# A change to a kernel

A Trainium2 kernel in Tile for eight cores. Each change is traced through the code before it is run; then its result is given, and at the end why.

## The inputs

From the reference program:

~~~python
kernel_name = 'mk_adj_resnorm_d4_adj_r2_f84c0d'
~~~

The reference program's inputs, by name, type and shape, before any split over the cores:

~~~text
x: bfloat16 [4096, 128]
adj: bfloat16 [4096, 4096]
L0_gnn_w_global: bfloat16 [1]
L0_gnn_w_local: bfloat16 [4096]
L0_gnn_W_agg: bfloat16 [128, 128]
L1_gnn_H_v: bfloat16 [128, 1]
L2_gnn_W1: bfloat16 [128, 16]
L2_gnn_W2: bfloat16 [16, 128, 128]
L2_gnn_b: bfloat16 [16, 128]
L3_gnn_W: bfloat16 [128, 128]
L3_gnn_b: bfloat16 [128]
~~~

## The kernel

This version passes the check below.

~~~python
import concourse.bass as bass
from concourse import mybir
from concourse.masks import make_identity
AF = mybir.ActivationFunctionType
OP = mybir.AluOpType
AX = mybir.AxisListType
ET = mybir.EngineType
BF = mybir.dt.bfloat16
F32 = mybir.dt.float32
I32 = mybir.dt.int32
EPS = 1e-5
RING = ("core_a", "core_b", "hbm")
SUM_LO, SUM_HI = 0.007, 8000.0
POOL_MUL = ((0, 1, 2), (0, 1, 2))
DVE_MUL = ((), (3, 4))
SPLIT_Z = (0, 1, 2, 3, 4)
GATHER = "R p q f -> S p R q f"
def input_shard_spec():
    return {"adj": (RING, None), "L0_gnn_w_local": (RING,)}
def kernel(tc, ins, outs):
    nc = tc.nc
    pid = nc.sync.partition_id()
    with tc.sbuf_pool(name="const", bufs=1) as cp, tc.sbuf_pool(name="work", bufs=1) as wk, \
            tc.psum_pool(name="psum", bufs=1) as pp:
        with tc.manual_schedule():
            body(tc, nc, pid, ins, outs, cp, wk, pp)
def body(tc, nc, pid, ins, outs, cp, wk, pp):
    x, adj, out = ins["x"], ins["adj"], outs[0]
    act, dve, pool, pe, sp = nc.scalar, nc.vector, nc.gpsimd, nc.tensor, nc.sync
    A = cp.tile([128, 8, 4, 512], BF, name="A")
    AT = cp.tile([128, 32, 512], BF, name="AT")
    MK = cp.tile([128, 2, 32, 256], BF, name="MK")
    ZE = cp.tile([128, 2, 32, 256], BF, name="ZE")
    xs = cp.tile([128, 16, 2, 128], BF, name="xs")
    xo = cp.tile([128, 4, 128], BF, name="xo")
    sc_all = cp.tile([128, 2, 8, 2], F32, name="sc_all")
    x1_all = cp.tile([128, 2, 8, 2, 129], BF, name="x1_all")
    z_all = cp.tile([128, 2, 8, 2, 129], BF, name="z_all")
    def as_rows(t):
        return t[:].rearrange("p h r q f -> p (h r q f)")[:, 0:4096].rearrange(
            "p (h r q f) -> p h r q f", h=2, r=8, q=2)
    x3_all, o_all = as_rows(x1_all), as_rows(z_all)
    scf32 = ZE[:, 1].rearrange("p t i -> p (t i)").bitcast(F32)
    base = scf32[:, 2048:2560].rearrange("p (b f) -> p b f", b=4)
    sB = scf32[:, 2560:3072]
    wagg = cp.tile([128, 128], BF, name="wagg")
    w1 = cp.tile([128, 16], BF, name="w1")
    w2 = cp.tile([128, 16, 128], BF, name="w2")
    b2 = cp.tile([16, 128], BF, name="b2")
    w3 = cp.tile([128, 128], BF, name="w3")
    hb = cp.tile([128, 128], BF, name="hb")
    b3 = cp.tile([128, 128], BF, name="b3")
    wl = cp.tile([128, 4], BF, name="wl")
    wg = cp.tile([128, 1], BF, name="wg")
    def bank(i, shape, dt, name):
        return pp.tile(shape, dt, name=name, tag=f"b{i}")
    def blocks(h):
        return (2 * h, 2 * h + 1)
    def cols(h):
        return slice(256 * h, 256 * h + 256)
    xr = x.rearrange("(u p q) f -> p u q f", u=16, q=2)
    ar = adj.rearrange("(h p q) j -> p h q j", h=2, q=2)
    def load_a(r, c0=0, c1=512):
        for h in range(2):
            eng = act if h and r == 0 else sp
            eng.dma_start(out=A[:, r, 2 * h:2 * h + 2, c0:c1], in_=ar[:, h, :, 512 * r + c0:512 * r + c1])
    def load_x(u0, u1):
        sp.dma_start(out=xs[:, u0:u1], in_=xr[:, u0:u1])
    load_a(0, 0, 256)
    load_a(0, 256, 512)
    act.preload_act_table_set("natural_log_exp_and_others")
    load_a(1)
    load_x(0, 4)
    sp.dma_start(out=wl[:].rearrange("p (h q) -> p h q", h=2),
                 in_=ins["L0_gnn_w_local"].rearrange("(h p q) -> p h q", h=2, q=2))
    sp.dma_start(out=wg[:], in_=ins["L0_gnn_w_global"][:].partition_broadcast(128))
    load_a(2)
    load_x(4, 8)
    load_a(3)
    load_x(8, 12)
    load_a(4)
    load_x(12, 16)
    load_a(5)
    load_a(6)
    load_a(7)
    sp.dma_start(out=xo[:].rearrange("p (h q) f -> p h q f", h=2),
                 in_=x[bass.ds(pid * 512, 512), :].rearrange("(h p q) f -> p h q f", h=2, q=2))
    sp.dma_start(out=wagg[:], in_=ins["L0_gnn_W_agg"][:, :])
    sp.dma_start(out=hb[:], in_=ins["L1_gnn_H_v"][:, :].rearrange("f o -> (o f)").partition_broadcast(128))
    sp.dma_start(out=w3[:], in_=ins["L3_gnn_W"][:, :])
    sp.dma_start(out=w1[:], in_=ins["L2_gnn_W1"][:, :])
    sp.dma_start(out=b2[:], in_=ins["L2_gnn_b"][:, :])
    sp.dma_start(out=b3[:], in_=ins["L3_gnn_b"][:].partition_broadcast(128))
    sp.dma_start(out=w2[:], in_=ins["L2_gnn_W2"].rearrange("k c f -> c k f"))
    idb = cp.tile([128, 128], BF, name="idb")
    idf = cp.tile([128, 128], F32, name="idf")
    ones = cp.tile([128, 128], F32, name="ones")
    ones_b = cp.tile([128, 1], BF, name="ones_b")
    epst = cp.tile([128, 1], F32, name="epst")
    x1b = wk.tile([128, 4, 129], BF, name="x1b")
    zb = wk.tile([128, 4, 129], BF, name="zb")
    dve.memset(ZE[:, 0, 0:2], 0.0)
    dve.memset(ones[:], 1.0)
    dve.memset(epst[:], EPS)
    make_identity(nc, idb[:])
    make_identity(nc, idf[:])
    pool.memset(ones_b[:], 1.0)
    pool.memset(x1b[:, :, 128:129], 1.0)
    pool.memset(zb[:, :, 128:129], 1.0)
    def keep_clock(n, i, src):
        warm = bank(i, [128, 512], F32, "warm")
        for _ in range(n):
            pe.matmul(warm[:], lhsT=src[:, 0:128], rhs=src, start=True, stop=True)
    keep_clock(5, 1, ZE[:, 0, 0:2, :].rearrange("p t i -> p (t i)"))
    with tc.collective(replica_groups=[list(range(8))], sems=10,
                       shared_outs=[sc_all[:], x1_all[:], z_all[:]]) as cc:
        sems = iter(cc.sems)
        def send(dst, src, pat=GATHER):
            sem = next(sems)
            inc = cc.remote_dma_broadcast_einops(dst, src, remote_sem=sem, repeat=pat)
            return lambda: cc.wait_inc(sem, inc, acquire=[dst])
        def ln_stats(y, bs, name):
            n = len(bs)
            st = wk.tile([128, n, 6], F32, name=name + "st")
            mv = wk.tile([128, n, 2], F32, name=name + "mv")
            rs = wk.tile([128, n], F32, name=name + "rs")
            nm = wk.tile([128, n], F32, name=name + "nm")
            for i, b in enumerate(bs):
                dve.bn_stats(st[:, i], y[:, b])
            for i in range(n):
                dve.bn_aggr(mv[:, i], st[:, i])
            return mv, rs, nm
        def ln_rstd(mv, rs):
            act.activation(rs[:], mv[:, :, 1], AF.Ln, bias=epst[:, 0:1])
            act.activation(rs[:], rs[:], AF.Exp, scale=-0.5)
        def ln_shift(mv, rs, nm):
            dve.scalar_tensor_tensor(nm[:], mv[:, :, 0], -1.0, rs[:], OP.mult, OP.mult)
        def ln_apply(dst, y, bs, rs, nm, engines):
            for i, b in enumerate(bs):
                e = engines[i]
                if e == "a":
                    act.activation(dst(b), y[:, b], AF.Identity, scale=rs[:, i:i + 1], bias=nm[:, i:i + 1])
                else:
                    eng = dve if e == "v" else pool
                    eng.tensor_scalar(dst(b), y[:, b], rs[:, i:i + 1], nm[:, i:i + 1], OP.mult, OP.add)
        sg = wk.tile([128, 5], F32, name="sg")
        s = wk.tile([128, 4], F32, name="s")
        s2 = wk.tile([128, 4], F32, name="s2")
        hc = wk.tile([128, 128], F32, name="hc")
        hm = wk.tile([128, 1], F32, name="hm")
        gb = wk.tile([128, 512], BF, name="gb")
        w3T = wk.tile([128, 128], BF, name="w3T")
        y = wk.tile([128, 4, 128], F32, name="y")
        g_ps = bank(0, [128, 512], F32, "g_ps")
        def slots(u):
            t = 16 * (u % 2) + 2 * (u // 2)
            return slice(t, t + 2)
        def transposes(u):
            p = bank(4 + u % 4, [128, 2, 4, 128], BF, "tp")
            for q in range(2):
                for b in range(4):
                    pe.transpose(p[:, q, b, :], A[:, u // 2, b, 256 * (u % 2) + q:256 * (u % 2) + 256:2], idb[:])
            dst = AT[:, slots(u)].rearrange("p k (b i) -> p k b i", b=4)
            if u < 15:
                act.copy(dst, p[:])
            else:
                act.copy(dst[:, 0], p[:, 0])
                dve.tensor_copy(dst[:, 1], p[:, 1])
        def layer0(u):
            for q in range(2):
                pe.matmul(g_ps[:], lhsT=xs[:, u, q, :], rhs=AT[:, slots(u)][:, q, :],
                          start=(u == 0 and q == 0), stop=(u == 15 and q == 1))
        def mask(u):
            grp = slots(u).start // 4
            for h in range(2):
                mk, at = MK[:, h, slots(u)], AT[:, slots(u), cols(h)]
                if grp in POOL_MUL[h] + DVE_MUL[h]:
                    dve.tensor_scalar(mk, at, 0.0, None, OP.not_equal)
                else:
                    dve.tensor_scalar(mk, at, 0.0, -1.0, OP.is_equal, OP.mult)
        for u in range(16):
            transposes(u)
            if u >= 2:
                layer0(u - 2)
            if 2 <= u <= 14:
                mask(u - 2)
            if u == 5:
                dve.tensor_scalar(sg[:, 0:4], wl[:], -1.0, 87.0, OP.mult, OP.min)
                dve.tensor_scalar(sg[:, 4:5], wg[:], -1.0, 87.0, OP.mult, OP.min)
            if u == 7:
                act.activation(sg[:], sg[:], AF.Exp)
            if u == 8:
                dve.tensor_scalar(sg[:], sg[:], 1.0, None, OP.add)
                dve.reciprocal(sg[:], sg[:])
                dve.tensor_scalar(s[:], sg[:, 0:4], sg[:, 4:5], None, OP.mult)
                dve.tensor_scalar(s2[:], s[:], -1.0, 2.0, OP.mult, OP.add)
            if u == 10:
                ps = bank(1, [128, 512], F32, "ps")
                for b in range(4):
                    pe.transpose(ps[:, 128 * b:128 * b + 128], s[:, b:b + 1].to_broadcast([128, 128]), idf[:])
            if u == 11:
                act.copy(sB, ps[:])
        for b in range(4):
            pool.tensor_scalar(base[:, b], xo[:, b], s2[:, b:b + 1], 0.0, OP.mult, OP.add)
        layer0(14)
        layer0(15)
        x1f = wk.tile([128, 4, 128], F32, name="x1f")
        sco = wk.tile([128, 4], F32, name="sco")
        junk = wk.tile([128, 4, 128], BF, name="junk")
        sraw = wk.tile([128, 4], F32, name="sraw")
        pa = [bank(1 + h, [128, 2, 128], F32, f"pa{h}") for h in range(2)]
        scf = sc_all[:].rearrange("p h r q -> p (h r q)")
        def gate(h):
            dve.tensor_tensor(gb[:, cols(h)], g_ps[:, cols(h)], sB[:, cols(h)], OP.mult)
            for q in range(2):
                b = 2 * h + q
                pe.matmul(pa[h][:, q], lhsT=gb[:, b * 128:(b + 1) * 128], rhs=wagg[:],
                          start=(q == 0), stop=True, skip_group_check=True)
        def stats0(h):
            dve.scalar_tensor_tensor(y[:, 2 * h:2 * h + 2], pa[h][:], 0.0, base[:, 2 * h:2 * h + 2], OP.max, OP.add)
            return ln_stats(y, blocks(h), f"l0{h}")
        def scores(h, mv, rs):
            ln_rstd(mv, rs)
            for b in blocks(h):
                dve.tensor_tensor_reduce(junk[:, b], y[:, b], hc[:], 1.0, 0.0, OP.mult, OP.add, sraw[:, b:b + 1])
            dve.tensor_tensor(sco[:, 2 * h:2 * h + 2], sraw[:, 2 * h:2 * h + 2], rs[:], OP.mult)
            return send(sc_all[:, h], sco[:, 2 * h:2 * h + 2], "R p q -> S p R q")
        def rows1(h, mv, rs, nm, engines):
            ln_shift(mv, rs, nm)
            ln_apply(lambda b: x1b[:, b, 0:128], y, blocks(h), rs, nm, engines)
            return send(x1_all[:, h], x1b[:, 2 * h:2 * h + 2])
        def logits(h, g):
            for t in range(4 * g, 4 * g + 4):
                at = AT[:, t].rearrange("p (h i) -> p h i", h=2)
                if g in SPLIT_Z:
                    dve.tensor_scalar(ZE[:, h, t], at[:, h], scf[:, t:t + 1], 60.0, OP.mult, OP.min)
                elif h == 0:
                    dve.tensor_scalar(ZE[:, :, t], at, scf[:, t:t + 1], 60.0, OP.mult, OP.min)
        def exps(h, g):
            ze = ZE[:, h, 4 * g:4 * g + 4]
            act.activation(ze, ze, AF.Exp)
        def mul_mask(eng, h, g):
            ze = ZE[:, h, 4 * g:4 * g + 4]
            eng.tensor_tensor(ze, ze, MK[:, h, 4 * g:4 * g + 4], OP.mult)
        gate(0)
        gate(1)
        dve.tensor_reduce(hm[:], hb[:], AX.X, OP.add)
        dve.tensor_scalar(hm[:], hm[:], 1.0 / 128, None, OP.mult)
        dve.tensor_scalar(hc[:], hb[:], hm[:, 0:1], None, OP.subtract)
        tw = bank(3, [128, 128], BF, "tw")
        pe.transpose(tw[:], w3[:], idb[:])
        act.copy(w3T[:], tw[:])
        keep_clock(14, 4, AT[:, 0, :])
        ln0 = stats0(0)
        w_sc = [scores(0, *ln0[:2])]
        w_x1 = [rows1(0, *ln0, "va")]
        w_sc[0]()
        ln1 = stats0(1)
        logits(0, 0)
        w_sc.append(scores(1, *ln1[:2]))
        exps(0, 0)
        w_x1.append(rows1(1, *ln1, "vv"))
        w_x1[0]()
        w_sc[1]()
        w_x1[1]()
        for h, ln in enumerate((ln0, ln1)):
            ln_apply(lambda b: x1f[:, b], y, blocks(h), ln[1], ln[2], "pp")
        x2b = wk.tile([128, 4, 128], BF, name="x2b")
        x2f = wk.tile([128, 4, 128], F32, name="x2f")
        x3b = wk.tile([128, 4, 128], BF, name="x3b")
        x3f = x1f
        ob = wk.tile([128, 4, 128], BF, name="ob")
        y2 = wk.tile([128, 4, 128], F32, name="y2")
        y3 = y4 = y2
        rec = wk.tile([128, 4], F32, name="rec")
        nT = wk.tile([16, 512], BF, name="nT")
        x2T = wk.tile([128, 512], BF, name="x2T")
        yb = wk.tile([128, 512], BF, name="yb")
        base3 = wk.tile([128, 4, 128], F32, name="base3")
        rsum = wk.tile([128, 4], F32, name="rsum")
        okq = wk.tile([128, 2, 2], BF, name="okq")
        oki = wk.tile([1, 1], I32, name="oki")
        u_sb = wk.tile([128, 4, 4, 256], BF, name="u_sb")
        node = wk.tile([128, 2, 16], BF, name="node")
        x1v = x1_all[:].rearrange("p h r q f -> p (h r q) f")
        zv = z_all[:].rearrange("p h r q f -> p (h r q) f")
        x3v = x3_all.rearrange("p h r q f -> p (h r q) f")
        num = [bank(h, [128, 2, 256], F32, f"num{h}") for h in range(2)]
        started = set()
        def attend(src, h, gs, stop=False):
            for g in gs:
                for t in range(4 * g, 4 * g + 4):
                    for q in range(2):
                        pe.matmul(num[h][:, q, 0:129], lhsT=src[:, h, t, 128 * q:128 * q + 128], rhs=x1v[:, t, :],
                                  start=(h not in started), stop=(stop and g == gs[-1] and t % 4 == 3), skip_group_check=True)
                        started.add(h)
        def row_sums(h):
            rc, sm = rec[:, 2 * h:2 * h + 2], num[h][:, :, 128]
            dve.tensor_scalar(rc, sm, 1e-30, None, OP.max)
            dve.tensor_scalar(okq[:, h], sm, SUM_LO, None, OP.is_ge)
            dve.reciprocal(rc, rc)
            dve.scalar_tensor_tensor(okq[:, h], sm, SUM_HI, okq[:, h], OP.is_le, OP.mult)
        def count_ok(h):
            for q in range(2):
                pe.matmul(ck[:], lhsT=ones_b[:], rhs=okq[:, h, q:q + 1],
                          start=(h == 0 and q == 0), stop=(h == 1 and q == 1), skip_group_check=True)
        def residual1(h):
            for q in range(2):
                b = 2 * h + q
                dve.scalar_tensor_tensor(y2[:, b], num[h][:, q, 0:128], rec[:, b:b + 1], x1f[:, b], OP.mult, OP.add)
        def x2_t(h):
            tp = bank(3, [128, 256], BF, "tp2")
            for q in range(2):
                pe.transpose(tp[:, q * 128:(q + 1) * 128], x2b[:, 2 * h + q], idb[:])
            dve.tensor_copy(x2T[:, cols(h)], tp[:])
        def nodes(h):
            nd = bank(3, [128, 2, 16], F32, "nd")
            for q in range(2):
                c = 256 * h + 128 * q
                pe.matmul(nd[:, q], lhsT=x2T[:, c:c + 128], rhs=w1[:], start=(q == 0), stop=True, skip_group_check=True)
            dve.tensor_copy(node[:], nd[:])
        spreads = {}
        def spread(h, g):
            nb = spreads[h, g] = bank(4 + g % 3, [128, 4, 256], BF, "nb")
            for i in range(4):
                for q in range(2):
                    pe.transpose(nb[:, i, q * 128:(q + 1) * 128],
                                 node[:, q, 4 * g + i:4 * g + i + 1].to_broadcast([128, 128]), idb[:])
        def scale_x(h, g):
            dve.tensor_tensor(u_sb[:, g], spreads[h, g][:], x2T[:, cols(h)].unsqueeze(1).to_broadcast([128, 4, 256]), OP.mult)
        def contract(h, g, zp):
            for i in range(4):
                for q in range(2):
                    pe.matmul(zp[:, q], lhsT=u_sb[:, g, i, q * 128:(q + 1) * 128], rhs=w2[:, 4 * g + i],
                              start=(g == 0 and i == 0 and q == 0), stop=(g == 3 and i == 3), skip_group_check=True)
        def node_n(h):
            np_ = bank(3, [16, 256], F32, "np")
            pe.matmul(np_[:], lhsT=w1[:], rhs=x2T[:, cols(h)], start=True, stop=True)
            act.copy(nT[:, cols(h)], np_[:])
        mask(14)
        attend(MK, 0, [3])
        for g in range(1, 8):
            logits(0, g)
            exps(0, g)
            if g == 2:
                mask(13)
            if g == 3:
                mask(15)
        for g in POOL_MUL[0]:
            mul_mask(pool, 0, g)
        attend(MK, 0, [4, 5, 6])
        attend(ZE, 0, [0, 3])
        attend(MK, 0, [7])
        attend(ZE, 0, [4, 1, 5, 6, 2, 7], stop=True)
        for g in range(3):
            logits(1, g)
        ck = bank(2, [1, 1], F32, "ck")
        row_sums(0)
        residual1(0)
        ln0 = ln_stats(y2, blocks(0), "l10")
        attend(MK, 1, [5, 6, 7])
        count_ok(0)
        logits(1, 3)
        for g in (0, 1, 5):
            exps(1, g)
        ln_rstd(*ln0[:2])
        ln_shift(*ln0)
        ln_apply(lambda b: x2b[:, b], y2, blocks(0), *ln0[1:], "vv")
        logits(1, 4)
        for g in (3, 4, 2, 6, 7):
            exps(1, g)
        for g in POOL_MUL[1]:
            mul_mask(pool, 1, g)
        ln_apply(lambda b: x2f[:, b], y2, blocks(0), *ln0[1:], "pp")
        attend(ZE, 1, [5])
        x2_t(0)
        attend(ZE, 1, [0])
        nodes(0)
        mul_mask(dve, 1, 3)
        spread(0, 0)
        attend(ZE, 1, [3])
        spread(0, 1)
        mul_mask(dve, 1, 4)
        scale_x(0, 0)
        attend(ZE, 1, [4, 1])
        spread(0, 2)
        scale_x(0, 1)
        scale_x(0, 2)
        attend(ZE, 1, [6, 2, 7], stop=True)
        spread(0, 3)
        zp0 = bank(7, [128, 2, 128], F32, "zp0")
        for g in range(3):
            contract(0, g, zp0)
        row_sums(1)
        residual1(1)
        ln1 = ln_stats(y2, blocks(1), "l11")
        count_ok(1)
        scale_x(0, 3)
        dve.tensor_scalar(oki[:], ck[:], 511.5, None, OP.is_ge)
        contract(0, 3, zp0)
        ln_rstd(*ln1[:2])
        ln_shift(*ln1)
        ln_apply(lambda b: x2b[:, b], y2, blocks(1), *ln1[1:], "va")
        node_n(0)
        dve.tensor_copy(zb[:, 0:2, 0:128], zp0[:])
        ln_apply(lambda b: x2f[:, b], y2, blocks(1), *ln1[1:], "pp")
        ok = nc.values_load(oki[0:1, 0:1], engines=[ET.PE, ET.Activation, ET.DVE, ET.Pool, ET.SP], min_val=0, max_val=1)
        with tc.If(ok < 1):
            with tc.sbuf_pool(name="fb", bufs=1) as fb:
                mrow = fb.tile([128, 4], F32, name="mrow")
                dgt = fb.tile([128, 128], F32, name="dgt")
                rm = fb.tile([128, 4], F32, name="rm")
                ef = fb.tile([128, 4, 128], BF, name="ef")
                eT = fb.tile([128, 4, 128], BF, name="eT")
                xs32 = xs[:].rearrange("p u q f -> p (u q f)").bitcast(F32)
                acc = xs32[:, 0:516].rearrange("p (b f) -> p b f", b=4)
                zf = xs32[:, 516:1028].rearrange("p (b f) -> p b f", b=4)
                pen = xs32[:, 1028:1540].rearrange("p (b f) -> p b f", b=4)
                sP = bank(4, [128, 128], F32, "sP")
                tP = bank(5, [128, 4, 128], BF, "tP")
                oP = [bank(6 + h, [128, 2, 256], F32, f"oP{h}") for h in range(2)]
                A6 = A[:].rearrange("p r b (h c q) -> p r b h c q", h=2, q=2)
                def true_logits(r, b):
                    dve.tensor_scalar(dgt[:], idf[:], sc_all[:, b // 2, bass.ds(r, 1), b % 2], None, OP.mult)
                    pe.matmul(sP[:], lhsT=ones[:], rhs=dgt[:], start=True, stop=True)
                    a = A6[:, bass.ds(r, 1), :, b // 2, :, b % 2].rearrange("p r b c -> p (r b) c")
                    dve.tensor_scalar(pen, a, 0.0, -3e38, OP.is_equal, OP.mult)
                    for i in range(4):
                        dve.tensor_tensor(zf[:, i], a[:, i], sP[:], OP.mult)
                    dve.tensor_tensor(zf, zf, pen, OP.add)
                dve.memset(mrow[:], -1e38)
                dve.memset(acc, 0.0)
                with tc.For_i(0, 8, 1) as r:
                    for b in range(4):
                        true_logits(r, b)
                        dve.tensor_reduce(rm[:], zf, AX.X, OP.max)
                        dve.tensor_tensor(mrow[:], mrow[:], rm[:], OP.max)
                dve.tensor_scalar(mrow[:], mrow[:], -1.0, None, OP.mult)
                with tc.For_i(0, 8, 1) as r:
                    for b in range(4):
                        true_logits(r, b)
                        for i in range(4):
                            act.activation(ef[:, i], zf[:, i], AF.Exp, bias=mrow[:, i:i + 1])
                            pe.transpose(tP[:, i], ef[:, i], idb[:])
                        dve.tensor_copy(eT[:], tP[:])
                        xv = x1_all[:, b // 2, bass.ds(r, 1), b % 2, :].rearrange("p r f -> p (r f)")
                        for i in range(4):
                            pe.matmul(oP[i // 2][:, i % 2, 0:129], lhsT=eT[:, i], rhs=xv,
                                      start=(i % 2 == 0), stop=True, skip_group_check=True)
                        for h in range(2):
                            dve.tensor_tensor(acc[:, 2 * h:2 * h + 2], acc[:, 2 * h:2 * h + 2], oP[h][:, :, 0:129], OP.add)
                dve.tensor_scalar(mrow[:], acc[:, :, 128], 1e-30, None, OP.max)
                dve.reciprocal(mrow[:], mrow[:])
                for i in range(4):
                    dve.scalar_tensor_tensor(y2[:, i], acc[:, i, 0:128], mrow[:, i:i + 1], x1f[:, i], OP.mult, OP.add)
                lnf = ln_stats(y2, (0, 1, 2, 3), "fb")
                ln_rstd(*lnf[:2])
                ln_shift(*lnf)
                ln_apply(lambda b: x2b[:, b], y2, (0, 1, 2, 3), *lnf[1:], "vvvv")
                ln_apply(lambda b: x2f[:, b], y2, (0, 1, 2, 3), *lnf[1:], "vvvv")
                x2_t(0)
                nodes(0)
                zpf = bank(7, [128, 2, 128], F32, "zpf")
                for g in range(4):
                    spread(0, g)
                    scale_x(0, g)
                    contract(0, g, zpf)
                node_n(0)
                dve.tensor_copy(zb[:, 0:2, 0:128], zpf[:])
        w_z = [send(z_all[:, 0], zb[:, 0:2])]
        x2_t(1)
        nodes(1)
        zp1 = bank(2, [128, 2, 128], F32, "zp1")
        acc2 = [bank(h, [128, 2, 256], F32, f"acc{h}") for h in range(2)]
        def node_bias(h):
            for q in range(2):
                b = 2 * h + q
                pe.matmul(acc2[h][:, q, 0:128], lhsT=nT[:, b * 128:(b + 1) * 128], rhs=b2[:],
                          start=(q == 0), stop=False, skip_group_check=True)
        def spmm2(ih, ts):
            for t in ts:
                for q in range(2):
                    b = 2 * ih + q
                    pe.matmul(acc2[ih][:, q, 0:129], lhsT=AT[:, t, b * 128:(b + 1) * 128], rhs=zv[:, t, :],
                              start=False, stop=(t == 31), skip_group_check=True)
        w_z[0]()
        node_bias(0)
        for g in range(3):
            spread(1, g)
            scale_x(1, g)
        spmm2(0, range(0, 2))
        spread(1, 3)
        scale_x(1, 3)
        contract(1, 0, zp1)
        spmm2(0, range(2, 4))
        contract(1, 1, zp1)
        spmm2(0, range(4, 6))
        node_n(1)
        contract(1, 2, zp1)
        spmm2(0, range(6, 8))
        contract(1, 3, zp1)
        dve.tensor_copy(zb[:, 2:4, 0:128], zp1[:])
        w_z.append(send(z_all[:, 1], zb[:, 2:4]))
        w_z[1]()
        node_bias(1)
        spmm2(0, range(8, 16))
        spmm2(1, range(16))
        spmm2(0, range(16, 32))
        spmm2(1, range(16, 32))
        w_x3 = []
        for h in range(2):
            dve.scalar_tensor_tensor(y3[:, 2 * h:2 * h + 2], acc2[h][:, :, 0:128], 0.0,
                                     x2f[:, 2 * h:2 * h + 2], OP.max, OP.add)
            ln = ln_stats(y3, blocks(h), f"l2{h}")
            ln_rstd(*ln[:2])
            ln_shift(*ln)
            ln_apply(lambda b: x3b[:, b], y3, blocks(h), *ln[1:], "va")
            w_x3.append(send(x3_all[:, h], x3b[:, 2 * h:2 * h + 2]))
            dve.tensor_copy(rsum[:, 2 * h:2 * h + 2], acc2[h][:, :, 128])
            ln_apply(lambda b: x3f[:, b], y3, blocks(h), *ln[1:], "pp")
        for w in w_x3:
            w()
        for b in range(4):
            dve.scalar_tensor_tensor(base3[:, b], b3[:], rsum[:, b:b + 1], x3f[:, b], OP.mult, OP.add)
        g3 = [bank(4 + h, [128, 256], F32, f"g3{h}") for h in range(2)]
        def spmm3(ih, ts):
            for t in ts:
                pe.matmul(g3[ih][:], lhsT=x3v[:, t, :], rhs=AT[:, t, cols(ih)], start=(t == 0), stop=(t == 31))
        spmm3(0, range(16))
        spmm3(1, range(16))
        spmm3(0, range(16, 32))
        outr = out.rearrange("(r h p q) f -> h p r q f", r=8, h=2, q=2)
        w_o = []
        for h in range(2):
            dve.tensor_copy(yb[:, cols(h)], g3[h][:])
            if h == 0:
                spmm3(1, range(16, 32))
            p4 = bank(6 + h, [128, 2, 128], F32, f"p4{h}")
            for q in range(2):
                b = 2 * h + q
                pe.matmul(p4[:, q], lhsT=yb[:, b * 128:(b + 1) * 128], rhs=w3T[:],
                          start=(q == 0), stop=True, skip_group_check=True)
            dve.tensor_tensor(y4[:, 2 * h:2 * h + 2], p4[:], base3[:, 2 * h:2 * h + 2], OP.add)
            ln = ln_stats(y4, blocks(h), f"l3{h}")
            ln_rstd(*ln[:2])
            ln_shift(*ln)
            ln_apply(lambda b: ob[:, b], y4, blocks(h), *ln[1:], "va")
            w_o.append(send(o_all[:, h], ob[:, 2 * h:2 * h + 2]))
        for h in range(2):
            w_o[h]()
            sp.dma_start(out=outr[h], in_=o_all[:, h])
~~~

## The check

Each version is built for the chip and then run in the instruction-level simulator with its race detector on. The run must end, and the outputs must be finite and agree with the reference within bounds. A version can fail by a data race, a semaphore race, a deadlock, NaN or inf, wrong values, a read of memory that it has not written, or a refusal by the build. The simulator fills memory that was never written with NaN and refuses most reads of bytes that still belong to an earlier tile. Tile gives a tile its slot at its first write; tiles of one tag take their slots in the order in which the code first writes them, while other ready work may be reordered; a deadlock over slots is found when the kernel is built.

## Change 1, to the kernel above

~~~diff
--- before.py
+++ after.py
@@ -11,8 +11,7 @@
 EPS = 1e-5
 RING = ("core_a", "core_b", "hbm")
 SUM_LO, SUM_HI = 0.007, 8000.0
-POOL_MUL = ((0, 1, 2), (0, 1, 2))
-DVE_MUL = ((), (3, 4))
+POOL_MUL = ((0, 1, 2), (5, 6, 7))
 SPLIT_Z = (0, 1, 2, 3, 4)
 GATHER = "R p q f -> S p R q f"
 def input_shard_spec():
@@ -174,7 +173,7 @@
             grp = slots(u).start // 4
             for h in range(2):
                 mk, at = MK[:, h, slots(u)], AT[:, slots(u), cols(h)]
-                if grp in POOL_MUL[h] + DVE_MUL[h]:
+                if grp in POOL_MUL[h]:
                     dve.tensor_scalar(mk, at, 0.0, None, OP.not_equal)
                 else:
                     dve.tensor_scalar(mk, at, 0.0, -1.0, OP.is_equal, OP.mult)
@@ -239,9 +238,9 @@
         def exps(h, g):
             ze = ZE[:, h, 4 * g:4 * g + 4]
             act.activation(ze, ze, AF.Exp)
-        def mul_mask(eng, h, g):
+        def mul_mask(h, g):
             ze = ZE[:, h, 4 * g:4 * g + 4]
-            eng.tensor_tensor(ze, ze, MK[:, h, 4 * g:4 * g + 4], OP.mult)
+            pool.tensor_tensor(ze, ze, MK[:, h, 4 * g:4 * g + 4], OP.mult)
         gate(0)
         gate(1)
         dve.tensor_reduce(hm[:], hb[:], AX.X, OP.add)
@@ -250,7 +249,7 @@
         tw = bank(3, [128, 128], BF, "tw")
         pe.transpose(tw[:], w3[:], idb[:])
         act.copy(w3T[:], tw[:])
-        keep_clock(14, 4, AT[:, 0, :])
+        keep_clock(21, 4, AT[:, 0, :])
         ln0 = stats0(0)
         w_sc = [scores(0, *ln0[:2])]
         w_x1 = [rows1(0, *ln0, "va")]
@@ -259,7 +258,9 @@
         logits(0, 0)
         w_sc.append(scores(1, *ln1[:2]))
         exps(0, 0)
-        w_x1.append(rows1(1, *ln1, "vv"))
+        w_x1.append(rows1(1, *ln1, "pp"))
+        logits(0, 1)
+        exps(0, 1)
         w_x1[0]()
         w_sc[1]()
         w_x1[1]()
@@ -321,7 +322,7 @@
             dve.tensor_copy(node[:], nd[:])
         spreads = {}
         def spread(h, g):
-            nb = spreads[h, g] = bank(4 + g % 3, [128, 4, 256], BF, "nb")
+            nb = spreads[h, g] = bank(4 + (g if h else g % 3), [128, 4, 256], BF, "nb")
             for i in range(4):
                 for q in range(2):
                     pe.transpose(nb[:, i, q * 128:(q + 1) * 128],
@@ -337,72 +338,81 @@
             np_ = bank(3, [16, 256], F32, "np")
             pe.matmul(np_[:], lhsT=w1[:], rhs=x2T[:, cols(h)], start=True, stop=True)
             act.copy(nT[:, cols(h)], np_[:])
+        logits(0, 2)
         mask(14)
-        attend(MK, 0, [3])
-        for g in range(1, 8):
-            logits(0, g)
+        mask(13)
+        for g in range(2, 8):
+            if g > 2:
+                logits(0, g)
             exps(0, g)
-            if g == 2:
-                mask(13)
-            if g == 3:
+            if g == 4:
                 mask(15)
         for g in POOL_MUL[0]:
-            mul_mask(pool, 0, g)
-        attend(MK, 0, [4, 5, 6])
-        attend(ZE, 0, [0, 3])
+            mul_mask(0, g)
+        attend(MK, 0, [3])
+        attend(ZE, 0, [0])
+        attend(MK, 0, [4, 5])
+        attend(ZE, 0, [3, 4, 1])
+        attend(MK, 0, [6])
+        attend(ZE, 0, [5])
         attend(MK, 0, [7])
-        attend(ZE, 0, [4, 1, 5, 6, 2, 7], stop=True)
-        for g in range(3):
-            logits(1, g)
+        attend(ZE, 0, [6, 2, 7], stop=True)
+        for g in (5, 6, 7):
+            exps(1, g)
+        logits(1, 0)
         ck = bank(2, [1, 1], F32, "ck")
         row_sums(0)
         residual1(0)
         ln0 = ln_stats(y2, blocks(0), "l10")
-        attend(MK, 1, [5, 6, 7])
+        attend(MK, 1, [0, 1, 2])
         count_ok(0)
-        logits(1, 3)
-        for g in (0, 1, 5):
-            exps(1, g)
+        logits(1, 1)
         ln_rstd(*ln0[:2])
         ln_shift(*ln0)
         ln_apply(lambda b: x2b[:, b], y2, blocks(0), *ln0[1:], "vv")
+        exps(1, 0)
+        exps(1, 1)
+        mul_mask(1, 5)
+        mul_mask(1, 6)
+        ln_apply(lambda b: x2f[:, b], y2, blocks(0), *ln0[1:], "pp")
+        mul_mask(1, 7)
+        logits(1, 2)
+        exps(1, 2)
+        attend(MK, 1, [3])
+        x2_t(0)
+        attend(MK, 1, [4])
+        nodes(0)
+        logits(1, 3)
+        exps(1, 3)
+        attend(ZE, 1, [5])
+        spread(0, 0)
         logits(1, 4)
-        for g in (3, 4, 2, 6, 7):
-            exps(1, g)
-        for g in POOL_MUL[1]:
-            mul_mask(pool, 1, g)
-        ln_apply(lambda b: x2f[:, b], y2, blocks(0), *ln0[1:], "pp")
-        attend(ZE, 1, [5])
-        x2_t(0)
+        exps(1, 4)
         attend(ZE, 1, [0])
-        nodes(0)
-        mul_mask(dve, 1, 3)
-        spread(0, 0)
-        attend(ZE, 1, [3])
         spread(0, 1)
-        mul_mask(dve, 1, 4)
         scale_x(0, 0)
-        attend(ZE, 1, [4, 1])
+        attend(ZE, 1, [1])
         spread(0, 2)
         scale_x(0, 1)
+        attend(ZE, 1, [6, 2])
         scale_x(0, 2)
-        attend(ZE, 1, [6, 2, 7], stop=True)
         spread(0, 3)
-        zp0 = bank(7, [128, 2, 128], F32, "zp0")
-        for g in range(3):
-            contract(0, g, zp0)
+        attend(ZE, 1, [3, 7, 4], stop=True)
         row_sums(1)
         residual1(1)
         ln1 = ln_stats(y2, blocks(1), "l11")
         count_ok(1)
+        zp0 = bank(7, [128, 2, 128], F32, "zp0")
+        for g in range(3):
+            contract(0, g, zp0)
+        dve.tensor_scalar(oki[:], ck[:], 511.5, None, OP.is_ge)
         scale_x(0, 3)
-        dve.tensor_scalar(oki[:], ck[:], 511.5, None, OP.is_ge)
         contract(0, 3, zp0)
+        keep_clock(6, 2, AT[:, 0, :])
         ln_rstd(*ln1[:2])
         ln_shift(*ln1)
         ln_apply(lambda b: x2b[:, b], y2, blocks(1), *ln1[1:], "va")
-        node_n(0)
-        dve.tensor_copy(zb[:, 0:2, 0:128], zp0[:])
+        act.copy(zb[:, 0:2, 0:128], zp0[:])
         ln_apply(lambda b: x2f[:, b], y2, blocks(1), *ln1[1:], "pp")
         ok = nc.values_load(oki[0:1, 0:1], engines=[ET.PE, ET.Activation, ET.DVE, ET.Pool, ET.SP], min_val=0, max_val=1)
         with tc.If(ok < 1):
@@ -465,7 +475,6 @@
                     spread(0, g)
                     scale_x(0, g)
                     contract(0, g, zpf)
-                node_n(0)
                 dve.tensor_copy(zb[:, 0:2, 0:128], zpf[:])
         w_z = [send(z_all[:, 0], zb[:, 0:2])]
         x2_t(1)
@@ -483,30 +492,29 @@
                     b = 2 * ih + q
                     pe.matmul(acc2[ih][:, q, 0:129], lhsT=AT[:, t, b * 128:(b + 1) * 128], rhs=zv[:, t, :],
                               start=False, stop=(t == 31), skip_group_check=True)
+        for g in range(4):
+            spread(1, g)
+            scale_x(1, g)
+        node_n(0)
+        node_n(1)
         w_z[0]()
         node_bias(0)
-        for g in range(3):
-            spread(1, g)
-            scale_x(1, g)
-        spmm2(0, range(0, 2))
-        spread(1, 3)
-        scale_x(1, 3)
+        node_bias(1)
         contract(1, 0, zp1)
+        contract(1, 1, zp1)
+        spmm2(0, range(2))
+        contract(1, 2, zp1)
         spmm2(0, range(2, 4))
-        contract(1, 1, zp1)
-        spmm2(0, range(4, 6))
-        node_n(1)
-        contract(1, 2, zp1)
-        spmm2(0, range(6, 8))
         contract(1, 3, zp1)
-        dve.tensor_copy(zb[:, 2:4, 0:128], zp1[:])
+        dve.tensor_copy(zb[:, 2, 0:128], zp1[:, 0])
+        act.copy(zb[:, 3, 0:128], zp1[:, 1])
         w_z.append(send(z_all[:, 1], zb[:, 2:4]))
         w_z[1]()
-        node_bias(1)
-        spmm2(0, range(8, 16))
+        spmm2(0, range(4, 16))
         spmm2(1, range(16))
         spmm2(0, range(16, 32))
         spmm2(1, range(16, 32))
+        keep_clock(9, 2, AT[:, 0, :])
         w_x3 = []
         for h in range(2):
             dve.scalar_tensor_tensor(y3[:, 2 * h:2 * h + 2], acc2[h][:, :, 0:128], 0.0,
@@ -516,7 +524,7 @@
             ln_shift(*ln)
             ln_apply(lambda b: x3b[:, b], y3, blocks(h), *ln[1:], "va")
             w_x3.append(send(x3_all[:, h], x3b[:, 2 * h:2 * h + 2]))
-            dve.tensor_copy(rsum[:, 2 * h:2 * h + 2], acc2[h][:, :, 128])
+            act.copy(rsum[:, 2 * h:2 * h + 2], acc2[h][:, :, 128])
             ln_apply(lambda b: x3f[:, b], y3, blocks(h), *ln[1:], "pp")
         for w in w_x3:
             w()
@@ -526,26 +534,36 @@
         def spmm3(ih, ts):
             for t in ts:
                 pe.matmul(g3[ih][:], lhsT=x3v[:, t, :], rhs=AT[:, t, cols(ih)], start=(t == 0), stop=(t == 31))
-        spmm3(0, range(16))
-        spmm3(1, range(16))
-        spmm3(0, range(16, 32))
         outr = out.rearrange("(r h p q) f -> h p r q f", r=8, h=2, q=2)
-        w_o = []
-        for h in range(2):
-            dve.tensor_copy(yb[:, cols(h)], g3[h][:])
-            if h == 0:
-                spmm3(1, range(16, 32))
-            p4 = bank(6 + h, [128, 2, 128], F32, f"p4{h}")
+        w_o, p4s = [], {}
+        def to_sbuf(h):
+            c = 256 * h
+            act.copy(yb[:, c:c + 128], g3[h][:, 0:128])
+            dve.tensor_copy(yb[:, c + 128:c + 256], g3[h][:, 128:256])
+        def times_w(h):
+            p4 = p4s[h] = bank(6 + h, [128, 2, 128], F32, f"p4{h}")
             for q in range(2):
                 b = 2 * h + q
                 pe.matmul(p4[:, q], lhsT=yb[:, b * 128:(b + 1) * 128], rhs=w3T[:],
                           start=(q == 0), stop=True, skip_group_check=True)
-            dve.tensor_tensor(y4[:, 2 * h:2 * h + 2], p4[:], base3[:, 2 * h:2 * h + 2], OP.add)
+        def last(h):
+            dve.tensor_tensor(y4[:, 2 * h:2 * h + 2], p4s[h][:], base3[:, 2 * h:2 * h + 2], OP.add)
             ln = ln_stats(y4, blocks(h), f"l3{h}")
             ln_rstd(*ln[:2])
             ln_shift(*ln)
             ln_apply(lambda b: ob[:, b], y4, blocks(h), *ln[1:], "va")
             w_o.append(send(o_all[:, h], ob[:, 2 * h:2 * h + 2]))
+        spmm3(0, range(16))
+        spmm3(1, range(4))
+        spmm3(0, range(16, 32))
+        to_sbuf(0)
+        spmm3(1, range(4, 9))
+        times_w(0)
+        spmm3(1, range(9, 32))
+        last(0)
+        to_sbuf(1)
+        times_w(1)
+        last(1)
         for h in range(2):
             w_o[h]()
             sp.dma_start(out=outr[h], in_=o_all[:, h])
~~~

### Trace

1. The diff, in order.
 - `POOL_MUL` becomes `((0,1,2),(5,6,7))` and `DVE_MUL` goes. `mask` tests `POOL_MUL[h]` only, and `mul_mask(h, g)` always runs on pool.
 - `keep_clock(21, 4, ...)` replaces 14 trips (tag b4).
 - `rows1(1, ...)` uses "pp". `logits(0,1)` and `exps(0,1)` move before three waits.
 - `spread`: tag b4..b7 for h=1.
 - The attention block is reordered: `logits`, `exps`, `mul_mask`, `attend`, `scale_x`, `mask(13)`, `mask(15)`.
 - `zp0` (b7) starts after `count_ok(1)`. `keep_clock(6, 2, ...)` is added on b2. The copy to `zb` goes to act. `node_n(0)` leaves both the main path and the `If`.
 - Layer 2: all four `spread(1,g)` come first, then both `node_n`, both `node_bias`. The `zp1` copy is split over dve and act. `keep_clock(9, 2, ...)` is added. `rsum` moves to act.
 - Layer 3: `to_sbuf`, `times_w`, `last`, with `spmm3(1)` split at 4 and 9.

2. Masks against attention terms. Pool groups hold 0/1 masks and multiply ZE. The others hold -1 where the adjacency is 0, and need `attend(MK)` to cancel exp(0)=1.
 - h=0: the MK list is [3], [4,5], [6], [7], the complement of (0,1,2). The ZE list is 0; 3,4,1; 5; 6,2,7, all eight once.
 - h=1: MK is [0,1,2], [3], [4], the complement of (5,6,7). ZE is 5; 0; 1; 6,2; 3,7,4, all eight once.
 - `mul_mask` runs for (0,0..2) and (1,5..7), each before its `attend(ZE)`. No call with an engine argument is left, and no use of `DVE_MUL`. The sums are complete.

3. Who writes MK before each read? `slots(14)` is t=14,15 (group 3); `slots(13)` is 28,29 and `slots(15)` is 30,31 (group 7). The early loop does u=0..12. `mask(14)` and `mask(13)` precede `attend(MK,0,[3])`; `mask(15)` at g==4 precedes `attend(MK,0,[7])` and `mul_mask(1,7)`. Groups 0, 1, 2, 4, 5 and 6 come from u up to 12: u=11 gives t=26,27, the end of group 6. All are written.

4. ZE. For g in 0..4 `SPLIT_Z` writes one half; for 5..7 `logits(0,g)` writes both. `exps(1,5..7)` follow that loop. `logits(1,0..4)` each precede `exps(1,0..4)`, and those precede their attends. Is each `exps` done once? h=0: 0, 1, then 2..7. h=1: 5,6,7, 0,1, 2, 3, 4. Yes. In the loop, `if g > 2` skips logits 2, issued just above, so no second overwrite.
 `base` is fp32 2048:2560 of ZE[:,1], hence t=16..19 (group 4); `sB` is t=20..23 (group 5). The last reader of `base` is `stats0(1)`, that of `sB` is `gate(1)`. The first overwrites are `logits(1,4)` and `logits(0,5)`, later in the text and on dve, as those readers are. No live data is lost.

5. Early `logits(0,1)`: it reads `scf[:, 4..7]`. The index is 16h+2r+q, so only h=0 scores are read, and `w_sc[0]()` stands before. `logits(0,2)` reads 8..11, also h=0. Groups 4..7 need h=1 scores and follow `w_sc[1]()`. Ordered.
 `rows1(1, ..., "pp")`: pool reads `y`, `rs`, `nm` in SBUF and writes `x1b`, also SBUF. The Trainium skill's PSUM page bars GpSimd from PSUM only, so the operand is legal.

6. `num` accumulation. The first `attend(h)` sets start on q=0 alone. By the PSUM page that clears the bits of the bank's quadrants, so q=1 and column 128 overwrite first. The first for h=1 is now `attend(MK,1,[0,1,2])`; num[1] is b1 and `ck` is b2, so no group clears another's bits. `stop` falls on g=7 (h=0) and g=4 (h=1), each the final entry of its list.

7. Bank 2 across `ck`, warm, `zp1`, warm. `count_ok(0)` has start at q=0 and `count_ok(1)` adds; does anything write b2 between? Only `attend`, `spread` and transposes run, in b0, b1, b3 and b4..b6. `oki` reads `ck` on dve before `keep_clock(6, 2)` is written in the text. Warm is a new tile of tag b2 with bufs=1, so its first write waits for `ck`'s release, and that release hangs on an earlier dve instruction. `zp1` then waits on warm (PE only). `keep_clock(9, 2)` waits on the two copies out of `zp1`, which the z send already needs. No cycle; the warm shape is [128,512] fp32, one bank.

8. Banks 4..7.
 - `spread(0,g)`: b4, b5, b6, b4. `spread(0,3)` needs `scale_x(0,0)`, which is written earlier and depends on `spread(0,0)` only.
 - `zp0` is b7; its reader is `act.copy(zb[:, 0:2, 0:128], zp0[:])`, before the `If`.
 - Inside the `If`: sP b4, tP b5, oP b6/b7, then nb b4..b6 and `zpf` b7, as the h=0 formula still gives.
 - `spread(1,3)` takes b7 after `zp0` or `zpf`, whose copies precede. `scale_x(1,3)` frees it, and `p4` h=1 follows much later. g3 in b4/b5 and p4 in b6 follow `scale_x(1,0..2)`.
 Every release precedes the next claim in program order, so no slot deadlock.

9. PE and DVE cross-waits near the end of attention. PE: count_ok(1), contract 0..2, contract 3. DVE: row_sums(1), residual1(1), stats, oki, scale_x(0,3). `oki` needs count_ok(1), which needs row_sums(1); contract 3 needs scale_x(0,3). The text order is a valid topological order.

10. `node_n(0)` after the `If`: `x2T[:, cols(0)]` is written by the earlier `x2_t(0)` or again in the fallback. `x2_t(1)` writes cols(1) only. `nT` is first read by `node_bias(0)`, after both `node_n`. `np`, `nd` and `tp2` share b3, each read by a copy before the next. Suspicion closed by `node_n(0)` / `node_n(1)` standing above `w_z[0]()`.

11. `node_bias(1)` earlier: its start clears b1, whose num[1] readers are `row_sums(1)` and `residual1(1)`, earlier. Column 128 of acc2 has a clear bit, so the first `spmm2` overwrites it. `spmm2(0)` covers 0..1, 2..3, 4..15, 16..31; `spmm2(1)` covers 0..15, 16..31. t<4 needs z half 0 only, and `w_z[0]()` precedes; t≥16 follows `w_z[1]()`.

12. Two engines in one PSUM bank. `to_sbuf` reads g3 columns 0:128 on act and 128:256 on dve; the `zp1` copies and `rsum` do likewise. The Trainium skill's PSUM page says even ACT-read with DVE-read on one bank and quadrant collides. Does something order them? Each pair reads one tile (g3[h], zp1, acc2[h]), and Tile serializes same-bank accesses by two engines within a tensor, adding the semaphores. Closed.

13. `u_sb` and `node` reuse. `scale_x(1,g)` overwrites `u_sb[:, g]` after contract(0,g) in program order; `nodes(1)` overwrites `node` after spread(0,3). Both are WAR pairs on tracked tiles.

14. Remote traffic. The sends stay sc0, x1_0, sc1, x1_1, z0, z1, x3_0, x3_1, o0, o1: ten semaphores, in the same pairing. x3 overwrites x1_all on peers: each core waits for every z1, and z1 needs that peer's finished num[1], while its z0 needs num[0]. o overwrites z_all: it needs all x3, and a peer's x3_1 follows its complete acc2[1], with x3_0 after acc2[0]. In-place reuse stays ordered.

15. Layer 3. `spmm3(1)` covers 0..3, 4..8, 9..31, with start at 0 and stop at 31; `spmm3(0)` is whole before `to_sbuf(0)`. `p4s[h]` is set in `times_w(h)` before `last(h)`. `base3` is complete before both. `w_o` gets h=0, then h=1.

16. Weighing: no fault survives. The riskiest new access is the act and dve pair on g3[h] in `to_sbuf`; it closes on Tile's same-bank serialization within one tile. Next is the b2 reuse by `keep_clock(6, 2)`, closed by `oki` read above it. The forecast is that the version passes.

Verdict before the run: it passes the check (chance of passing: 88 in 100).

### Result

The version passed the check.

## Why change 1 passed

A near version read memory that it had not written, or went out of bounds:

~~~text
concourse.bass_interp.WorkerFailure: Worker process crashed during simulation: 1 (exit code 1), 2 (exit code 1), 3 (exit code 1), 4 (exit code 1), 5 (exit code 1), 7 (exit code 1), 8 (exit code 1)
Worker 1 raised RuntimeError: Attempt to read data for sbuf tensor ZE_110 (id: 9) accessed memory that's uninitialized
(The other workers' errors are in this exception's `raised`, and on stderr.)
~~~

From that version to this one:

~~~diff
--- before.py
+++ after.py
@@ -371,6 +371,6 @@
         ln_shift(*ln0)
         ln_apply(lambda b: x2b[:, b], y2, blocks(0), *ln0[1:], "vv")
-        for g in range(5):
-            exps(1, g)
+        exps(1, 0)
+        exps(1, 1)
         mul_mask(1, 5)
         mul_mask(1, 6)
@@ -378,4 +378,5 @@
         mul_mask(1, 7)
         logits(1, 2)
+        exps(1, 2)
         attend(MK, 1, [3])
         x2_t(0)
@@ -383,7 +384,9 @@
         nodes(0)
         logits(1, 3)
+        exps(1, 3)
         attend(ZE, 1, [5])
         spread(0, 0)
         logits(1, 4)
+        exps(1, 4)
         attend(ZE, 1, [0])
         spread(0, 1)
~~~

The fragile place is the half of `ZE` for h=1, whose groups 0 to 4 get their bytes from separate `logits(1, g)` calls now spread between PE work. `exps(h, g)` runs in place: it reads `ZE[:, h, 4 * g:4 * g + 4]`, so those four slots must already be written. Tile tracks such a dependency only backwards in the text and does not bring a later writer forward.

The passing version writes `exps(1, 2)` directly after `logits(1, 2)`, and likewise for 3 and 4; 0 and 1 follow `logits(1, 0)` and `logits(1, 1)`. Groups 5 to 7 are filled for both halves by `logits(0, g)`.

The near version ran `for g in range(5): exps(1, g)` with `logits(1, 2)`, `logits(1, 3)` and `logits(1, 4)` still below it. Its message names `ZE_110` as uninitialized. The first such read in the text is `exps(1, 2)`: t=8..11 of h=1 had no writer yet. Group 3 was equally bare. Group 4 had been written, as `base` (t=16..19), so stale data, not unwritten bytes, would have been read there.

The deciding rule, a read before any write, comes from the message. On a chip (not run), the later `logits` would also leave raw logits without the exponential for `attend`.

The trace in hindsight. Step 4 decided it: "`logits(1,0..4)` each precede `exps(1,0..4)`", the very order the near version broke. Step 16 ranked the `g3` pair and the `b2` reuse as riskiest; the near run shows a break at the order closed in step 4 instead.

Step 7 is false in "Only `attend`, `spread` and transposes run, in b0, b1, b3 and b4..b6": between the two `count_ok` calls `attend` serves h=1 only, so b0 is not written, and the matmuls of `nodes(0)` also run, in b3. The conclusion that b2 is untouched stands. Step 8 is inexact in that `scale_x(0,0)` depends on `spread(0,0)` only: it also reads `x2T`, which `x2_t(0)` writes earlier in the text, so its order stands.

The pass settles, at the build, the slot order of steps 7 and 8 and, for the simulator, the paired PSUM reads of step 12 and the in-place sends of step 14; it does not settle these last two for the chip.

To carry over. When in-place steps such as `exps` are regrouped or interleaved with their producers, list for each group the first write of exactly those slots and check that it stands earlier in the text; a buffer reused for other data can hide part of the fault.
